# Keeping the gathered source rows of the last edge groups in SBUF from the attention-logit phase to the final aggregation phase

A Trainium2 kernel in raw Bass, reviewed for correctness before it was run.

## The reference

~~~python
import numpy as np
import jax
import jax.numpy as jnp
def _softmax(x, axis=-1):
    return jax.nn.softmax(x, axis=axis)
def _gelu(x):
    return jax.nn.gelu(x, approximate=True)
def _silu(x):
    return jax.nn.silu(x)
def _sigmoid(x):
    return jax.nn.sigmoid(x)
def _layernorm(x, axis=-1, eps=1e-05):
    m = jnp.mean(x, axis=axis, keepdims=True)
    v = jnp.var(x, axis=axis, keepdims=True)
    return (x - m) / jnp.sqrt(v + eps)
def _scatter_add(tgt, idx, src, axis=0):
    return tgt.at[idx].add(src)
def _segment_sum(src, seg, n):
    return jax.ops.segment_sum(src, seg, n)
kernel_name = 'mk_gnn_resnorm_d4_gnn_r32_4f6c92'
def setup_inputs(seed: int=0):
    np.random.seed(seed)
    _w = jnp.asarray
    def _rec_inputs():
        import jax
        import jax.numpy as jnp
        _gk = jax.random.key(seed)
        x = -0.000202 + 1 * jax.random.normal(jax.random.fold_in(_gk, 1), (50000, 128), jnp.float32)
        src = jax.random.randint(jax.random.fold_in(_gk, 2), (25000,), 0, 50000, jnp.int32)
        dst = jnp.minimum((50000 * jax.random.uniform(jax.random.fold_in(_gk, 3), (25000,)) ** 2.0).astype(jnp.int32), 49999)
        _o = jnp.argsort(dst, stable=True)
        src = src[_o]
        dst = dst[_o]
        edge_attr_64 = 0.000189758 + 1.00013 * jax.random.normal(jax.random.fold_in(_gk, 12), (25000, 64), jnp.float32)
        return (x, src, dst, edge_attr_64)
    x, src, dst, edge_attr_64 = _rec_inputs()
    def _L0_gnn_setup():
        import jax, jax.numpy as jnp
        import numpy as np
        N_NODES = 50000
        NEG_SLOPE = 0.2
        def gat_layer(x, W, attn_l, attn_r, bias, src, dst, num_nodes):
            H, D = attn_l.shape
            feat = (x @ W).reshape(num_nodes, H, D)
            el = jnp.sum(feat * attn_l[None], axis=-1)
            er = jnp.sum(feat * attn_r[None], axis=-1)
            e = jax.nn.leaky_relu(el[src] + er[dst], NEG_SLOPE)
            m = jax.ops.segment_max(e, dst, num_segments=num_nodes)
            ee = jnp.exp(e - m[dst])
            s = jax.ops.segment_sum(ee, dst, num_segments=num_nodes)
            alpha = ee / s[dst]
            msg = feat[src] * alpha[:, :, None]
            rst = jax.ops.segment_sum(msg, dst, num_segments=num_nodes)
            return rst + bias.reshape(1, H, D)
        key = jax.random.key(seed)
        ks = jax.random.split(key, 12)
        in_dim, hid, heads, out_dim = (128, 16, 4, 128)
        n_edges = 25000
        x = jax.random.normal(ks[0], (N_NODES, in_dim), dtype=jnp.float32)
        src = jax.random.randint(ks[1], (n_edges,), 0, N_NODES, dtype=jnp.int32)
        dst = jax.random.randint(ks[2], (n_edges,), 0, N_NODES, dtype=jnp.int32)
        sc1 = 1.0 / np.sqrt(in_dim)
        W1 = jax.random.normal(ks[3], (in_dim, heads * hid), dtype=jnp.float32) * sc1
        al1 = jax.random.normal(ks[4], (heads, hid), dtype=jnp.float32) * 0.1
        ar1 = jax.random.normal(ks[5], (heads, hid), dtype=jnp.float32) * 0.1
        b1 = jnp.zeros((heads * hid,), dtype=jnp.float32)
        in2 = heads * hid
        sc2 = 1.0 / np.sqrt(in2)
        W2 = jax.random.normal(ks[6], (in2, out_dim), dtype=jnp.float32) * sc2
        al2 = jax.random.normal(ks[7], (1, out_dim), dtype=jnp.float32) * 0.1
        ar2 = jax.random.normal(ks[8], (1, out_dim), dtype=jnp.float32) * 0.1
        b2 = jnp.zeros((out_dim,), dtype=jnp.float32)
        return {'x': x, 'src': src, 'dst': dst, 'W1': W1, 'al1': al1, 'ar1': ar1, 'b1': b1, 'W2': W2, 'al2': al2, 'ar2': ar2, 'b2': b2}
    _L0_gnn_all = _L0_gnn_setup()
    _L0_gnn_in = {k: v for k, v in _L0_gnn_all.items() if k in ('W1', 'al1', 'ar1', 'b1', 'W2', 'al2', 'ar2', 'b2')}
    del _L0_gnn_all
    def _L1_gnn_setup():
        import jax, jax.numpy as jnp
        import numpy as np
        N = 50000
        E = 20000
        D = 128
        key = jax.random.key(seed)
        k1, k2, k3, k4 = jax.random.split(key, 4)
        x = jax.random.normal(k1, (N, D), dtype=jnp.float32)
        edge_index = jax.random.randint(k2, (2, E), 0, N, dtype=jnp.int64)
        W = jax.random.normal(k3, (D, D), dtype=jnp.float32) * (1.0 / np.sqrt(D))
        b = jax.random.normal(k4, (D,), dtype=jnp.float32) * 0.01
        return {'x': x, 'edge_index': edge_index, 'W': W, 'b': b}
    _L1_gnn_all = _L1_gnn_setup()
    _L1_gnn_in = {k: v for k, v in _L1_gnn_all.items() if k in ('W', 'b')}
    del _L1_gnn_all
    def _L2_gnn_setup():
        import jax, jax.numpy as jnp
        import numpy as np
        NODE_DIM, EDGE_DIM, OUT_DIM = (128, 64, 128)
        N_NODES, N_EDGES = (50000, 25000)
        key = jax.random.key(seed)
        ks = jax.random.split(key, 12)
        x = jax.random.normal(ks[0], (N_NODES, NODE_DIM), dtype=jnp.float32)
        edge_index = jax.random.randint(ks[1], (2, N_EDGES), 0, N_NODES, dtype=jnp.int64)
        edge_attr = jax.random.normal(ks[2], (N_EDGES, EDGE_DIM), dtype=jnp.float32)
        s = 0.05
        W1 = jax.random.normal(ks[3], (NODE_DIM + EDGE_DIM, OUT_DIM), dtype=jnp.float32) * s
        b1 = jnp.zeros((OUT_DIM,), dtype=jnp.float32)
        W2 = jax.random.normal(ks[4], (OUT_DIM, OUT_DIM), dtype=jnp.float32) * s
        b2 = jnp.zeros((OUT_DIM,), dtype=jnp.float32)
        Wm = jax.random.normal(ks[5], (OUT_DIM, OUT_DIM), dtype=jnp.float32) * s
        bm = jnp.zeros((OUT_DIM,), dtype=jnp.float32)
        Wx = jax.random.normal(ks[6], (OUT_DIM, OUT_DIM), dtype=jnp.float32) * s
        bx = jnp.zeros((OUT_DIM,), dtype=jnp.float32)
        Ws = jax.random.normal(ks[7], (OUT_DIM, OUT_DIM), dtype=jnp.float32) * s
        bs = jnp.zeros((OUT_DIM,), dtype=jnp.float32)
        return {'x': x, 'edge_index': edge_index, 'edge_attr': edge_attr, 'W1': W1, 'b1': b1, 'W2': W2, 'b2': b2, 'Wm': Wm, 'bm': bm, 'Wx': Wx, 'bx': bx, 'Ws': Ws, 'bs': bs}
    _L2_gnn_all = _L2_gnn_setup()
    _L2_gnn_in = {k: v for k, v in _L2_gnn_all.items() if k in ('W1', 'b1', 'W2', 'b2', 'Wm', 'bm', 'Wx', 'bx', 'Ws', 'bs')}
    del _L2_gnn_all
    def _L3_gnn_setup():
        import jax, jax.numpy as jnp
        import numpy as np
        N = 50000
        E = 25000
        IN = 128
        H = 1
        C = 128
        NEG_SLOPE = 0.2
        key = jax.random.key(seed)
        k1, k2, k3, k4, k5 = jax.random.split(key, 5)
        x = jax.random.normal(k1, (N, IN), jnp.float32)
        src = jax.random.randint(k2, (E,), 0, N)
        dst = jax.random.randint(k3, (E,), 0, N)
        loops = jnp.arange(N)
        edge_index = jnp.stack([jnp.concatenate([src, loops]), jnp.concatenate([dst, loops])]).astype(jnp.int64)
        W = jax.random.normal(k4, (IN, H * C), jnp.float32) * np.float32(1.0 / np.sqrt(IN))
        att = jax.random.normal(k5, (H, 2 * C), jnp.float32) * np.float32(0.1)
        bias = jnp.zeros((H * C,), jnp.float32)
        return {'x': x, 'edge_index': edge_index, 'W': W, 'att': att, 'bias': bias}
    _L3_gnn_all = _L3_gnn_setup()
    _L3_gnn_in = {k: v for k, v in _L3_gnn_all.items() if k in ('W', 'att', 'bias')}
    del _L3_gnn_all
    return {'x': x, 'src': src, 'dst': dst, 'edge_attr_64': edge_attr_64, 'L0_gnn_W1': _L0_gnn_in['W1'], 'L0_gnn_al1': _L0_gnn_in['al1'], 'L0_gnn_ar1': _L0_gnn_in['ar1'], 'L0_gnn_b1': _L0_gnn_in['b1'], 'L0_gnn_W2': _L0_gnn_in['W2'], 'L0_gnn_al2': _L0_gnn_in['al2'], 'L0_gnn_ar2': _L0_gnn_in['ar2'], 'L0_gnn_b2': _L0_gnn_in['b2'], 'L1_gnn_W': _L1_gnn_in['W'], 'L1_gnn_b': _L1_gnn_in['b'], 'L2_gnn_W1': _L2_gnn_in['W1'], 'L2_gnn_b1': _L2_gnn_in['b1'], 'L2_gnn_W2': _L2_gnn_in['W2'], 'L2_gnn_b2': _L2_gnn_in['b2'], 'L2_gnn_Wm': _L2_gnn_in['Wm'], 'L2_gnn_bm': _L2_gnn_in['bm'], 'L2_gnn_Wx': _L2_gnn_in['Wx'], 'L2_gnn_bx': _L2_gnn_in['bx'], 'L2_gnn_Ws': _L2_gnn_in['Ws'], 'L2_gnn_bs': _L2_gnn_in['bs'], 'L3_gnn_W': _L3_gnn_in['W'], 'L3_gnn_att': _L3_gnn_in['att'], 'L3_gnn_bias': _L3_gnn_in['bias']}
def reference(x, src, dst, edge_attr_64, L0_gnn_W1, L0_gnn_al1, L0_gnn_ar1, L0_gnn_b1, L0_gnn_W2, L0_gnn_al2, L0_gnn_ar2, L0_gnn_b2, L1_gnn_W, L1_gnn_b, L2_gnn_W1, L2_gnn_b1, L2_gnn_W2, L2_gnn_b2, L2_gnn_Wm, L2_gnn_bm, L2_gnn_Wx, L2_gnn_bx, L2_gnn_Ws, L2_gnn_bs, L3_gnn_W, L3_gnn_att, L3_gnn_bias):
    import jax
    import jax.numpy as jnp
    def _L0_gnn_ref(x, src, dst, W1, al1, ar1, b1, W2, al2, ar2, b2):
        import jax, jax.numpy as jnp
        import numpy as np
        N_NODES = 50000
        NEG_SLOPE = 0.2
        def gat_layer(x, W, attn_l, attn_r, bias, src, dst, num_nodes):
            H, D = attn_l.shape
            feat = (x @ W).reshape(num_nodes, H, D)
            el = jnp.sum(feat * attn_l[None], axis=-1)
            er = jnp.sum(feat * attn_r[None], axis=-1)
            e = jax.nn.leaky_relu(el[src] + er[dst], NEG_SLOPE)
            m = jax.ops.segment_max(e, dst, num_segments=num_nodes)
            ee = jnp.exp(e - m[dst])
            s = jax.ops.segment_sum(ee, dst, num_segments=num_nodes)
            alpha = ee / s[dst]
            msg = feat[src] * alpha[:, :, None]
            rst = jax.ops.segment_sum(msg, dst, num_segments=num_nodes)
            return rst + bias.reshape(1, H, D)
        h = gat_layer(x, W1, al1, ar1, b1, src, dst, N_NODES)
        h = jax.nn.elu(h.reshape(N_NODES, -1))
        h = gat_layer(h, W2, al2, ar2, b2, src, dst, N_NODES)
        return h[:, 0, :]
    def _L1_gnn_ref(x, edge_index, W, b):
        import jax, jax.numpy as jnp
        import numpy as np
        N = 50000
        E = 20000
        D = 128
        src = edge_index[0]
        dst = edge_index[1]
        n = x.shape[0]
        deg = jax.ops.segment_sum(jnp.ones((dst.shape[0],), dtype=x.dtype), dst, num_segments=n)
        deg_inv = jnp.where(deg > 0, 1.0 / deg, 0.0)
        edge_weight = deg_inv[dst]
        h = x @ W.T
        msg = h[src] * edge_weight[:, None]
        out = jax.ops.segment_sum(msg, dst, num_segments=n)
        return out + b
    def _L2_gnn_ref(x, edge_index, edge_attr, W1, b1, W2, b2, Wm, bm, Wx, bx, Ws, bs):
        import jax, jax.numpy as jnp
        import numpy as np
        NODE_DIM, EDGE_DIM, OUT_DIM = (128, 64, 128)
        N_NODES, N_EDGES = (50000, 25000)
        num_nodes = x.shape[0]
        src, dst = (edge_index[0], edge_index[1])
        combined = jnp.concatenate([x[dst], edge_attr], axis=-1)
        messages = jax.nn.relu(combined @ W1 + b1) @ W2 + b2
        agg_sum = jax.ops.segment_sum(messages, dst, num_segments=num_nodes)
        count = jax.ops.segment_sum(jnp.ones((messages.shape[0],), dtype=messages.dtype), dst, num_segments=num_nodes)
        agg_mean = agg_sum / jnp.maximum(count, 1.0)[:, None]
        agg_max = jax.ops.segment_max(messages, dst, num_segments=num_nodes)
        agg_max = jnp.where(jnp.isneginf(agg_max), 0.0, agg_max)
        out = agg_mean @ Wm + bm + (agg_max @ Wx + bx) + (agg_sum @ Ws + bs)
        return out
    def _L3_gnn_ref(x, edge_index, W, att, bias):
        import jax, jax.numpy as jnp
        import numpy as np
        N = 50000
        E = 25000
        IN = 128
        H = 1
        C = 128
        NEG_SLOPE = 0.2
        h = (x @ W).reshape(-1, H, C)
        src, dst = (edge_index[0], edge_index[1])
        hi = h[dst]
        hj = h[src]
        alpha = jnp.einsum('ehc,hc->eh', hi, att[:, :C]) + jnp.einsum('ehc,hc->eh', hj, att[:, C:])
        alpha = jax.nn.leaky_relu(alpha, NEG_SLOPE)
        m = jax.ops.segment_max(alpha, dst, num_segments=N)
        m = jnp.where(jnp.isfinite(m), m, 0.0)
        a = jnp.exp(alpha - m[dst])
        s = jax.ops.segment_sum(a, dst, num_segments=N)
        a = a / (s[dst] + 1e-16)
        out = jax.ops.segment_sum(hj * a[:, :, None], dst, num_segments=N)
        return out.reshape(-1, H * C) + bias
    edge_index = jnp.stack([src, dst])
    x = _layernorm(x + _L0_gnn_ref(x, src, dst, L0_gnn_W1, L0_gnn_al1, L0_gnn_ar1, L0_gnn_b1, L0_gnn_W2, L0_gnn_al2, L0_gnn_ar2, L0_gnn_b2), axis=-1)
    x = _layernorm(x + _L1_gnn_ref(x, edge_index, L1_gnn_W, L1_gnn_b), axis=-1)
    x = _layernorm(x + _L2_gnn_ref(x, edge_index, edge_attr_64, L2_gnn_W1, L2_gnn_b1, L2_gnn_W2, L2_gnn_b2, L2_gnn_Wm, L2_gnn_bm, L2_gnn_Wx, L2_gnn_bx, L2_gnn_Ws, L2_gnn_bs), axis=-1)
    x = _layernorm(x + _L3_gnn_ref(x, edge_index, L3_gnn_W, L3_gnn_att, L3_gnn_bias), axis=-1)
    return x
_drawn_inputs = setup_inputs
def setup_inputs(seed=0):
    import zlib
    import numpy as np
    out = dict(_drawn_inputs(seed))
    spreads = {'L0_gnn_b1': (0.0, 0.1),
     'L0_gnn_b2': (0.0, 0.1),
     'L2_gnn_b1': (0.0, 0.384),
     'L2_gnn_b2': (0.0, 0.1),
     'L2_gnn_bm': (0.0, 0.1),
     'L2_gnn_bx': (0.0, 0.1),
     'L2_gnn_bs': (0.0, 0.1),
     'L3_gnn_bias': (0.0, 0.1)}
    factors = {'L0_gnn_al1': 5.143, 'L0_gnn_ar1': 8.0, 'L0_gnn_ar2': 8.0, 'L1_gnn_b': 5.986}
    for name, (base, spread) in spreads.items():
        noise = np.random.default_rng([zlib.crc32(name.encode()), seed]).standard_normal(out[name].shape)
        drawn = base * np.exp(spread * noise) if base else spread * noise
        out[name] = jnp.asarray(drawn.astype(out[name].dtype))
    for name, factor in factors.items():
        out[name] = (out[name] * factor).astype(out[name].dtype)
    return out
~~~

## The kernel before

This version passed the check below.

Parts that the change does not touch are left out, as marked.

~~~python
from contextlib import ExitStack
import concourse.bass as bass
from concourse import mybir
F32 = mybir.dt.float32
BF16 = mybir.dt.bfloat16
F16 = mybir.dt.float16
I32 = mybir.dt.int32
U32 = mybir.dt.uint32
U8 = mybir.dt.uint8
ALU = mybir.AluOpType
ACT = mybir.ActivationFunctionType
X = mybir.AxisListType.X
P = 128
N, E, F = 50000, 25000, 128
HEADS, HID = 4, 16
HF = HEADS * HID
FW = HF + HEADS
XW = FW + 3
PW = XW + HEADS
HW = HF + 1
EF = 64
GT = 4
GE = GT * P
NG = -(-E // GE)
NT = NG * GT
CH = 2 * P
HI = -(-N // P)
NQ = NT * P // CH
EP = NT * P
RING = 4
BODIES = NG // RING
NJ = N // P
NTAIL = N - NJ * P
NQD = 2 * NG
NC = NQD * GT
CN = 5
DQ = 6
QC = 0
Q0 = 18
SKIP = 1 << 16
BIG = 1.0e38
FAR = -3.0e38
EPS = 1e-5
SLOPE = 0.2
assert NG % RING == 1 and NQ * 2 == NT and NJ == (NQD - 1) * GT + 2
def program(nc, x, src, dst, ea, W1, al1, ar1, b1, W2, al2, ar2, b2, L1W, L1b,
            M1, m1, M2, m2, Mm, bm, Mx, bx, Ms, bs, W3, att, b4, out):
    def dram(name, shape, dt=F32):
        return nc.dram_tensor(name, shape, dt, kind="Internal").ap()
    hidden_e = dram("hidden_e", (EP + P, HW))
    srclo_d = dram("srclo_d", (EP,), BF16)
    x1_t = dram("x1_t", (2 * EP, F))
    x3_t = dram("x3_t", (N + EP, F))
    xd_e = dram("xd_e", (NG, P, GT * F))
    xsrc_e = dram("xsrc_e", (NG, P, GT * F))
    x1_e = x1_t[0:EP, :].rearrange("(g p c) f -> g p (c f)", p=P, c=GT)
    x1s_e = x1_t[EP:2 * EP, :].rearrange("(g p c) f -> g p (c f)", p=P, c=GT)
    x3s_e = x3_t[N:N + EP, :].rearrange("(g p c) f -> g p (c f)", p=P, c=GT)
# ... lines 59 to 63 left out
    with ExitStack() as ctx:
        def sb(name, shape, dt=F32):
            return ctx.enter_context(nc.sbuf_tensor(name, shape, dt))
        def sem(name):
            return ctx.enter_context(nc.semaphore(name))
        bank = [ctx.enter_context(nc.psum_tensor(f"bank{n}", [P, 512], F32)) for n in range(8)]
# ... lines 70 to 88 left out
        BB = sb("BB", [P, 16])
# ... lines 90 to 127 left out
        SRC, DST, FIRST, HID = range(4)
# ... lines 129 to 141 left out
        MX = part(2, 2 * GE).rearrange("p (s e) -> p s e", s=2)
# ... lines 143 to 155 left out
        G = sb("G", [P, 2, GE])
        z = sb("z", [P, 2, GT, F])
        hT = sb("hT", [P, 2, 3, GE])
        zz = z[:, :, :, :].rearrange("p s t f -> p (s t f)")
        before, after, raw, tmpw = zz[:, 0:NQ], zz[:, NQ:2 * NQ], zz[:, 2 * P:3 * P], zz[:, 3 * P:4 * P]
        hcol = zz[0:HF, 4 * P:5 * P]
        srclo = zz[:, 5 * P:6 * P].bitcast(BF16)
        blocks = [t.rearrange("p n -> p n") for t in (
            msg[:, :, :, :].rearrange("p s t f -> p (s t f)"), G[:, :, :].rearrange("p s e -> p (s e)"),
            z[:, :, :, :].rearrange("p s t f -> p (s t f)"), xload[:, :, :, :].rearrange("p s t f -> p (s t f)"),
            outf[:, 0:2, :].rearrange("p s e -> p (s e)"), outf[:, 2:4, :].rearrange("p s e -> p (s e)"),
            big[:, NT * FW:NT * FW + 2 * GE],
            xT[:, 0, :, :].rearrange("p n e -> p (n e)"), xT[:, 1, :, :].rearrange("p n e -> p (n e)"),
            hT[:, 0, 0:2, :].rearrange("p n e -> p (n e)"), hT[:, 1, 0:2, :].rearrange("p n e -> p (n e)"))]
        wide = [blocks[n].rearrange("p (h c) -> p h c", h=HEADS) for n in (0, 1, 2, 9, 4, 5, 6)]
        kf = [t.rearrange("p (k f) -> p k f", f=F) for t in blocks]
        dq = hT[:, :, :, :].rearrange("p s n e -> p (s n) e").rearrange("p k (t f) -> p k t f", f=F)
        dqf = hT[:, :, :, :].rearrange("p s n e -> p (s n) e")
        dxT = msg[:, :, :, :].rearrange("p s t f -> p s (t f)")
        stat = xlast[:, 0:2 * NC].rearrange("p (c n) -> p c n", n=2)
        cross = sb("cross", [P, NC, CN])
        est = sb("est", [P, NT, 2])
        ecov = sb("ecov", [P, NT, CN])
        alpha3, found = dlo[:, :], dhi
        sd = sb("sd", [P, GT])
        epsc = sb("epsc", [P, 1])
        stats = sb("stats", [P, 3 * GT, 6])
        mv = sb("mv", [P, 1, GT, 2])
        rn = sb("rn", [P, 2, GT, 2])
        dots = sb("dots", [P, GT, 2])
        logit, own = feat[:, :, HF:HF + 1], feat[:, :, HF + 1]
        alpha = sb("alpha", [P, NT, HEADS])
        carry = sb("carry", [P, 4, HEADS])
        R1 = G
        brow = xlast[0:1, 0:GE]
        zf, Gf = (t.rearrange("p s e -> p (s e)") for t in (z[:, :, :, :].rearrange("p s t f -> p s (t f)"), G[:, :, :]))
        xTf = xT[:, :, :, :].rearrange("p s n e -> p (s n e)")
        ohlo = [xloadf.rearrange("p r e -> p (r e)").bitcast(BF16)[:, n * GE:(n + 1) * GE].rearrange("p (c n) -> p c n", n=P)
                for n in range(4)]
        ohhi = [t.bitcast(BF16)[:, 0:GT * HI].rearrange("p (c n) -> p c n", n=HI)
                for t in (zf, Gf, blocks[4], blocks[5])]
        alpha4 = xTf[:, 3 * GE:3 * GE + NC]
        hist = xTf[:, 4 * HI:5 * HI]
        mcols = [xTf[:, n * HI:(n + 1) * HI] for n in range(4)]
        bits = hT[:, :, :, :].rearrange("p s n e -> p (s n e)").bitcast(BF16)
        oht = [bits[:, n * GE:(n + 1) * GE] for n in range(3)]
        slb = [bits[:, (3 + n) * GE:(4 + n) * GE] for n in range(4)]
        picked = msg[:, :, :, :].rearrange("p s t f -> p (s t f)").bitcast(BF16)[:, 0:GT * HI].rearrange("p (c n) -> p c n", n=HI)
        cvf = cv[:, :, :].rearrange("p n c -> p (n c)")
        etemps = [cvf[:, n * NT:(n + 1) * NT] for n in range(4)]
        ntemps = [cvf[:, 4 * NT + n * NC:4 * NT + (n + 1) * NC] for n in range(4)]
# ... lines 207 to 220 left out
        SHARED = {
# ... lines 222 to 237 left out
        def shared(name):
# ... lines 239 to 246 left out
            for t, per in users.items():
                if t == tag:
                    return "g_" + kind + slot, start
                start += per * uses
        def wait(eng, name, n):
            sem_name, start = shared(name)
            eng.wait_ge(sem_of(sem_name), n + start)
            if eng is nc.sync and not isinstance(n, int):
                pause(eng)
        def pause(eng):
            pass
        phases = {}
# ... lines 259 to 264 left out
        def need(eng, name, n, per=1):
            if n > 0:
                wait(eng, name, n * per)
        def skip():
            pass
# ... lines 270 to 282 left out
        def count(eng, name, i, j, lag=0, per=1):
            n = RING * i + j + 1 - lag
            if isinstance(n, int) and n <= 0:
                return
            wait(eng, name, n * per)
        def slot_done(eng, name, i, j, per, lag=0):
            n = i + 1 - lag
            if isinstance(n, int) and n <= 0:
                return
            wait(eng, f"{name}{j}", n * per)
        class Chain:
            done = 0
# ... lines 295 to 302 left out
            def link(self, ins):
                self.do(ins)
                self.hold()
        def four(g):
            return bass.ds(g * GT, GT)
        def col(v):
# ... lines 309 to 311 left out
        FULL = E // CH
        REST = E - FULL * CH
        PREP_PE = {name: n + 1 for n, name in enumerate(['endrows', 'degc', 'wt', 'bt', 'm3', 'wa', 'bb', 'hrow0'])}
        PREP_DVE = {name: n + 1 for n, name in enumerate(['ends', 'links', 'tomake', 'biasc', 'attb', 'bcols'])}
# ... lines 316 to 548 left out
        LOADS = 26
        def at_tiles(step):
            for g in range(NG):
                step(g // RING, g % RING)
        def gather(pool, to, table, kind, g, done):
            for c in range(GT):
                nc.gpsimd.indirect_dma_start(
                    to(c), None, table, bass.IndirectOffsetOnAxis(ap=idx[:, kind, (g + 1) * GT + c:(g + 1) * GT + c + 1].bitcast(U32), axis=0)
                ).then_inc(done, 16)
        def scatter(pool, frm, table, kind, g, done):
            for c in range(GT):
                nc.gpsimd.indirect_dma_start(
# ... lines 561 to 589 left out
                    .then_inc(S("e_rm" if masked else tag + "_st"), 1)
            return stage
        def norm_mask(v):
            def stage(i, j):
                s = j % 2
                count(v, "e_rm", i, j)
                v.tensor_tensor(rn[:, s], rn[:, s], lastR[:, four(RING * i + j)].unsqueeze(2).to_broadcast([P, GT, 2]),
                                ALU.mult).then_inc(S("e_st"), 1)
            return stage
        def norm_sqrt(a, tag, i, j):
            count(a, tag + "_var", i, j)
            nc.scalar.activation(sd[:, 0:GT], mv[:, 0, 0:GT, 1], ACT.Sqrt, bias=epsc[:]).then_inc(S(tag + "_sd"), 1)
        def norm_apply(frm, to, sc):
            for k in range(GT):
                ins = nc.scalar.activation(to[:, k, :], frm[:, k, :], ACT.Identity,
                                           bias=sc[:, k, 1:2], scale=sc[:, k, 0:1])
            return ins
        Q = slice(0, NQ)
        def softmax_tensor(pe, turn, nh, lg, work, spread):
            ee, fs, bs_ = work[3], work[4], work[5]
            fm, bm_ = work[1], work[2]
            if spread is not None:
                kind = spread[0]
                link = linkf if kind is first else linkb
                at = slice(CH - 1, CH) if kind is first else slice(0, 1)
                for r in range(2):
                    ins = nc.tensor.transpose(bank[2][Q, r * P:(r + 1) * P],
                                              own[:, :].rearrange("p (q r) -> p r q", r=2)[:, r, :], ident[:])
                ins.then_inc(S("sm_own"), 1)
                pe.wait_ge(S("sm_ownscan"), turn)
                nc.tensor.matmul(bank[3][Q, 0:1], link[Q, :], work[6][Q, 0, at],
                                 start=True, stop=True).then_inc(S("sm_owncarry"), 1)
            for r in range(2):
                for h in range(nh):
                    ins = nc.tensor.transpose(bank[r][Q, h * P:(h + 1) * P],
                                              lg.rearrange("p (q r) h -> p r h q", r=2)[:, r, h, :], ident[:])
            ins.then_inc(S("sm_lg"), 1)
            pe.wait_ge(S("sm_max"), turn + 1)
            for h in range(nh):
                nc.tensor.transpose(bank[4][Q, h * NQ:(h + 1) * NQ], fm[Q, h, CH - 1:CH].to_broadcast([NQ, NQ]),
# ... lines 630 to 632 left out
            ins.then_inc(S("sm_maxrow"), 1)
            pe.wait_ge(S("sm_sum"), turn + 1)
            nc.tensor.matmul(bank[6][Q, 0:nh], linkf[Q, :], fs[Q, :, CH - 1], start=True, stop=True)
            nc.tensor.matmul(bank[6][Q, nh:2 * nh], linkb[Q, :], bs_[Q, :, 0], start=True, stop=True) \
                .then_inc(S("sm_sumcarry"), 1)
            pe.wait_ge(S("sm_alpha"), turn + 1)
            for r in range(2):
                for h in range(nh):
                    ins = nc.tensor.transpose(bank[r][:, h * NQ:(h + 1) * NQ], ee[Q, h, r * P:(r + 1) * P],
                                              ident[Q, 0:NQ])
            ins.then_inc(S("sm_back"), 1)
        def softmax_vector(v, turn, nh, work, spread, guard, to):
            c = Chain(v)
            lg, fm, bm_, ee, fs, bs_, tot = (work[n] for n in range(7))
            def flat(t):
                return t[Q].rearrange("p h c -> p (h c)")
            def scans(to, keep, frm, ini, op0, op1, rev):
                for h in range(nh):
                    o, d0, d1 = to[Q, h, :], keep[Q, :], frm[Q, h, :]
# ... lines 652 to 656 left out
            if spread is not None:
                kind = spread[0]
                keep, edge = (keepf, head) if kind is first else (keepb, tail)
                v.wait_ge(S("sm_own"), turn)
                c.link(v.tensor_tensor(work[7][Q, 0, :], bank[2][Q, 0:CH], kind[Q, :], ALU.mult))
                d0, d1, o = keep[Q, :], work[7][Q, 0, :], work[6][Q, 0, :]
# ... lines 663 to 665 left out
                v.sem_inc(S("sm_ownscan"), 1)
                v.wait_ge(S("sm_owncarry"), turn)
                c.link(v.tensor_copy(carry[Q, 3, 0:1], bank[3][Q, 0:1]))
                c.link(v.scalar_tensor_tensor(work[7][Q, 0, :], edge[Q, :], carry[Q, 3, 0:1], work[6][Q, 0, :],
                                              ALU.mult, ALU.add))
            v.wait_ge(S("sm_lg"), turn + 1)
            for r in range(2):
                o = lg[Q, :, r * P:(r + 1) * P]
# ... lines 674 to 683 left out
            v.sem_inc(S("sm_max"), 1)
            v.wait_ge(S("sm_maxrow"), turn + 1)
            for n, pen, b in ((0, linkbp, 4), (1, linkfp, 5)):
                for h in range(nh):
# ... lines 688 to 699 left out
            v.sem_inc(S("sm_centred"), 1)
            v.wait_ge(S("sm_exp"), turn + 1)
            scans(fs, keepf, ee, 0.0, ALU.mult, ALU.add, False)
            scans(bs_, keepb, ee, 0.0, ALU.mult, ALU.add, True)
# ... lines 704 to 706 left out
            c.link(v.tensor_tensor(flat(tot), flat(tot), flat(bs_), ALU.add))
            v.wait_ge(S("sm_sumcarry"), turn + 1)
            c.link(v.tensor_copy(carry[Q, 2, 0:nh], bank[6][Q, 0:nh]))
            c.link(v.tensor_copy(carry[Q, 3, 0:nh], bank[6][Q, nh:2 * nh]))
# ... lines 711 to 719 left out
            v.sem_inc(S("sm_alpha"), 1)
            v.wait_ge(S("sm_back"), turn + 1)
            for r in range(2):
                c.do(v.tensor_copy(to.rearrange("p (q r) h -> p r h q", r=2)[:, r, :, :],
                                   bank[r][:, 0:nh * NQ].rearrange("p (h q) -> p h q", h=nh)))
            c.hold()
        def softmax_scalar(a, turn, nh, work):
            a.wait_ge(S("sm_centred"), turn + 1)
            nc.scalar.activation(work[3][Q].rearrange("p h c -> p (h c)"), work[0][Q].rearrange("p h c -> p (h c)"),
                                 ACT.Exp).then_inc(S("sm_exp"), 1)
# ... lines 730 to 827 left out
        def a_scalar(a):
# ... lines 829 to 832 left out
            def columns(g):
                s, j = g % 2, g % RING
                gathered(a, "a", g, 2 * GT * 16)
                a.dma_start(edge_row(xd_e, g), ringf[:, j, 1, :]).then_inc(S(f"a_out{j}"), 16)
                need(a, "a_tr", g + 1)
                need(a, "a_mm", g - 1)
# ... lines 839 to 841 left out
            def feats(g):
# ... lines 843 to 845 left out
                nc.scalar.activation(ecov[:, four(g), 0:3], o[:, :, FW:XW], ACT.Copy)
                nc.scalar.activation(alpha[:, four(g), :], o[:, :, XW:PW], ACT.Copy).then_inc(S("a_feat"), 1)
            for g in range(NG + 1):
                if g < NG:
# ... lines 850 to 854 left out
            for j in range(RING):
                wait(a, f"a_out{j}", 16 * (BODIES + (j == 0)))
        def a_vector(v):
            def build(n):
# ... lines 859 to 899 left out
            v.tensor_copy(hist, bank[1][:, 0:HI]).then_inc(S("hist"), 1)
            wait(v, "a_feat", NG)
            v.tensor_tensor(feat[:, :, HF:FW], feat[:, :, HF:FW], alpha[:], ALU.add)
        def rates_vector(v, steps, tag, cov, mom, alpha_, scale, temp):
# ... lines 904 to 937 left out
                return step
            return [layer(n) for n in range(steps)]
        def rates_scalar(a, steps, tag, temp):
            var, root = temp[0], temp[3]
            def layer(n):
                def step():
                    a.wait_ge(S(tag + "_rvar"), n + 1)
                    nc.scalar.activation(root, var, ACT.Sqrt, bias=epsc[:]).then_inc(S(tag + "_root"), 1)
                return step
            return [layer(n) for n in range(steps)]
        def edge_row(t, g):
            return t[bass.ds(g, 1)].rearrange("a p f -> (a p) f")
        def weigh(v, i, j, frm, width, heads, rev=False):
            s = j % 2
            g = RING * i + j
            if rev:
                g = NG - 1 - g
            if frm is None:
                slot_done(v, "h_xs", i, j, 16)
                pause(v)
                rowsv = ring[:, j, 0, :, 0:width]
            else:
                rowsv = frm[:, four(g), 0:width]
            o = msg[:, s, :, 0:width]
            if heads > 1:
                d = width // heads
                return v.tensor_tensor(o.rearrange("p t (h d) -> p t h d", h=heads),
                                       rowsv.rearrange("p t (h d) -> p t h d", h=heads),
                                       alpha[:, four(g), 0:heads].unsqueeze(3).to_broadcast([P, GT, heads, d]),
                                       ALU.mult)
            return v.tensor_tensor(o, rowsv, alpha[:, four(g), 0:1].to_broadcast([P, GT, width]), ALU.mult)
        def next_of(i, j):
            return (i, j + 1) if j + 1 < RING else (i + 1, 0)
        def scan_sum(v, tag, i, j, width, src_ap, dst_t, rev=False, op=None, c=None):
            s = j % 2
            g = RING * i + j
            m = cont[0:width, bass.ds(g * GE, GE)]
            o = dst_t[0:width, s, :]
            start = isinstance(i, int) and i == 0 and j == 0
# ... lines 977 to 979 left out
            return v.tensor_tensor_scan(o, m, src_ap, ini, ALU.mult, ALU.add)
        def weighing(v, tag, frm, width, heads, rev=False):
            def stage(i, j):
                count(v, tag + "_tr", i, j, 2)
                pause(v)
                weigh(v, i, j, frm, width, heads, rev).then_inc(S(tag + "_msg"), 1)
            return stage
        def scanning(v, tag, width, rev=False):
            def stage(i, j):
                s = j % 2
# ... lines 990 to 992 left out
                count(v, "b_exp" if tag == "b" else tag + "_mm", i, j, 2)
                scan_sum(v, tag, i, j, width, bank[s][0:width, :], G, rev).then_inc(S(tag + "_scan"), 1)
            return stage
        def map_table(v):
# ... lines 997 to 1020 left out
        def b_vector(v):
# ... lines 1022 to 1027 left out
            pipeline(v, [(-1, weighing(v, "b", feat, HF, HEADS)), (2, join), (0, scanning(v, "b", HF))],
                     [rates_vector(v, 3, "e", ecov, est, alpha3, est, etemps)[0], map_table(v)])
        def turning(pe, tag, width):
            def stage(i, j):
                s = j % 2
# ... lines 1033 to 1055 left out
        def b_scalar(a):
# ... lines 1057 to 1065 left out
            def rows(i, j):
# ... lines 1067 to 1070 left out
                nc.scalar.activation(outf[:, j, 0:GT * HW].rearrange("p (c f) -> p c f", f=HW), ps[:, :, 0:HW],
                                     ACT.Copy).then_inc(S("b_row"), 1)
                nc.scalar.activation(own[:, four(RING * i + j)], ps[:, :, HW], ACT.Copy).then_inc(S("b_er"), 1)
            pipeline(a, [(0, split), (2, rows)], [rates_scalar(a, 3, "e", etemps)[0], skip])
        def b_pool(pool):
            nc.gpsimd.memset(xload[:], 0.0).then_inc(S("b_zero"), 1)
        def b_sync(sp):
            sp.wait_ge(S("b_zero"), 1)
# ... lines 1079 to 1215 left out
        def c_scalar(a):
            def apply(g):
                need(a, "c_z", g + 1)
                slot_done(a, "c_out", g // RING, g % RING, 16, 1)
                norm_apply(z[:, g % 2], outr[:, g % RING], est[:, four(g), :]).then_inc(S("c_row"), 1)
            def copy(g):
                gathered(a, "c", g, GT * 16)
# ... lines 1223 to 1245 left out
        def c_sync(sp):
            sp.wait_ge(S("srclo_out"), 16)
            def load(g):
# ... lines 1249 to 1251 left out
                need(sp, "c_z", g - 1)
                sp.dma_start(xloadf[:, g % 2, :], edge_row(xsrc_e, g)).then_inc(S(f"c_ld{g % 2}"), 16)
            def store(g):
                need(sp, "c_row", g + 1)
                sp.dma_start(edge_row(x1s_e, g), outf[:, g % RING, :]).then_inc(S(f"c_out{g % RING}"), 16)
            def node_load(q):
                need(sp, "o_x", q - 2)
# ... lines 1259 to 1271 left out
            for s in range(3):
                if QC:
                    sp.wait_ge(S(f"o_out{s}"), 32 * len(range(s, QC, 3)))
            for j in range(RING):
                wait(sp, f"c_out{j}", 16 * (BODIES + (j == 0)))
        def attend_vector(v, tag, frm, width, rev):
            if width < P:
                v.memset(G[width:width + 1, :, :], 1.0).then_inc(S(tag + "_ones"), 1)
            else:
                v.tensor_copy(brow.rearrange("p (t f) -> p t f", f=F), bias[0:1, 3:4, :].to_broadcast([1, GT, F])) \
                    .then_inc(S(tag + "_ones"), 1)
            def residual(i, j):
                s = j % 2
                count(v, tag + "_mm", i, j)
                wait(v, f"{tag}_ld{s}", 16 * (2 * i + j // 2 + 1))
                count(v, tag + "_row", i, j, 2)
                v.tensor_tensor(z[:, s], bank[2 + s][:].rearrange("p (t f) -> p t f", f=F), xload[:, s], ALU.add) \
                    .then_inc(S(tag + "_z"), 1)
            pipeline(v, [(0, scanning(v, tag, width, rev)), (2, norm_rate(v, tag)),
                         (-1, weighing(v, tag, frm, width, 1, rev)), (2, norm_shift(v, tag)), (1, residual),
                         (1, norm_stats(v, tag)), (1, norm_var(v, tag))])
        def attend_tensor(pe, tag, width, W, b):
            def project(i, j):
                s = j % 2
# ... lines 1296 to 1303 left out
                ins.then_inc(S(tag + "_mm"), 1)
            wait(pe, tag + "_ones", 1)
            pipeline(pe, [(0, turning(pe, tag, width)), (1, project)])
        def attend_scalar(a, tag, stored):
# ... lines 1308 to 1313 left out
            groups(a, step)
        def attend_pool(pool, tag, table, kind, rev):
            def step(i, j):
                g = RING * i + j
                count(pool, tag + "_row", i, j)
                scatter(pool, lambda c: outr[:, j, c, :], table, kind, NG - 1 - g if rev else g, S(f"{tag}_sc{j}"))
            at_tiles(step)
            for j in range(RING):
                wait(pool, f"{tag}_sc{j}", GT * 16 * (BODIES + (j == 0)))
        def linear_sync(sp, tag, table, to, rev, used, more=None, also=()):
            def load(i, j):
                s = j % 2
                g = RING * i + j
                count(sp, tag + used, i, j, 2)
                sp.dma_start(xloadf[:, s, :], edge_row(table, NG - 1 - g if rev else g)) \
                    .then_inc(S(f"{tag}_ld{s}"), 16)
            def rows(i, j):
                g = RING * i + j
                count(sp, tag + "_msg", i, j, RING)
                sp.dma_start(ringf[:, j, 0, :], edge_row(more, NG - 1 - g if rev else g)) \
                    .then_inc(S(f"{tag}_xs{j}"), 16)
            def store(i, j):
                g = RING * i + j
                count(sp, tag + "_row", i, j)
                sp.dma_start(edge_row(to, NG - 1 - g if rev else g), outf[:, j, :]).then_inc(S(f"{tag}_out{j}"), 16)
            if more is None:
                pipeline(sp, [(0, load), (3, store)] + list(also))
            else:
                pipeline(sp, [(-1, rows), (1, load)])
            if to is not None:
                for j in range(RING):
                    wait(sp, f"{tag}_out{j}", 16 * (BODIES + (j == 0)))
        def e_pool(pool):
            def step(i, j):
                count(pool, "e_tr", i, j, RING)
                gather(pool, lambda c: ring[:, j, 0, c, :], x1_t, X1I, RING * i + j, S(f"e_in{j}"))
            at_tiles(step)
        def e_tensor(pe):
            def turn(i, j):
                s = j % 2
                slot_done(pe, "e_in", i, j, GT * 16)
# ... lines 1355 to 1371 left out
            def local(i, j):
                g = RING * i + j
                s = g % 2
                wait(pe, f"s_ld{g % 4}", 16 * (g // 4 + 1))
                need(pe, "s_ecT", g + 1)
                need(pe, "s_row", g - 1)
# ... lines 1378 to 1381 left out
        def e_local_sync(sp):
            def load(i, j):
                g = RING * i + j
                need(sp, "s_mm", g - 3)
                sp.dma_start(dqf[:, g % 4, :], edge_row(xsrc_e, g)).then_inc(S(f"s_ld{g % 4}"), 16)
            def store(i, j):
                g = RING * i + j
                need(sp, "s_row", g + 1)
                sp.dma_start(edge_row(x3s_e, g), dxT[:, g % 2, :]).then_inc(S(f"s_out{g % 2}"), 16)
            return (0, load), (3, store)
        def e_vector(v):
            def residual(i, j):
                s = j % 2
                g = RING * i + j
                count(v, "e_mm", i, j)
                wait(v, f"e_ld{s}", 16 * (2 * i + j // 2 + 1))
                count(v, "e_row", i, j, 2)
                for k in range(GT):
# ... lines 1400 to 1411 left out
        def e_scalar(a):
# ... lines 1413 to 1423 left out
            def local(i, j):
                g = RING * i + j
                need(a, "s_mm", g + 1)
                if g >= 2:
                    wait(a, f"s_out{g % 2}", 16 * (g // 2))
                for k in range(GT):
                    ins = nc.scalar.activation(dxT[:, g % 2, k * F:(k + 1) * F], bank[5 + g % 2][:, k * F:(k + 1) * F],
# ... lines 1431 to 1434 left out
        def f_sync(sp):
# ... lines 1436 to 1438 left out
            def load(i, j):
# ... lines 1440 to 1444 left out
                if isinstance(i, int) and i == 0 and j == 0:
                    full = (E - (NG - 1) * GE) // P
                    base = (NG - 1) * GE
                    wait(sp, "f_pad", 1)
                    sp.dma_start(eaR[:, s, 0:full, :], ea[base:base + full * P, :].rearrange("(c p) f -> p c f", p=P)) \
                        .then_inc(S(f"f_ea{s}"), 16)
# ... lines 1451 to 1547 left out
        def f_vector(v):
            v.memset(eaR[:, 0], 0.0).then_inc(S("f_pad"), 1)
            def scale(i, j):
                norm_rate(v, "f")(i, j)
                norm_shift(v, "f")(i, j)
            def spread(i, j):
                start = isinstance(i, int) and i == 0 and j == 0
                if start:
# ... lines 1556 to 1582 left out
                    .then_inc(S("f_max"), 1)
            def columns(i, j):
                s = j % 2
                count(v, "f_mm2", i, j)
                count(v, "f_back", i, j, 2)
                v.scalar_tensor_tensor(bT2[:, s, :], bank[5][:], m3c[:], X2T[:, j, :], ALU.add, ALU.add) \
                    .then_inc(S("f_bT"), 1)
            def residual(i, j):
                s = j % 2
                count(v, "f_back", i, j)
                count(v, "f_zA", i, j)
                count(v, "f_row", i, j, 2)
                v.tensor_tensor(z[:, s], bank[7][:].rearrange("p (t f) -> p t f", f=F), zA[:, s], ALU.add) \
                    .then_inc(S("f_z"), 1)
            pipeline(v, [(3, scale), (-1, spread), (0, penalty), (0, totals), (2, residual), (2, norm_stats(v, "f")),
                         (2, norm_var(v, "f")), (1, columns)])
        def g_pool(pool):
            def step(i, j):
                slot_done(pool, "g_out", i, j, 16, 1)
                count(pool, "g_dot", i, j, RING)
                gather(pool, lambda c: ring[:, j, 0, c, :], x3_t, X3I, RING * i + j, S(f"g_in{j}"))
            at_tiles(step)
        def g_vector(v):
            c = Chain(v)
            def step(g):
                j, s = g % RING, g % 2
                wait(v, f"g_ld{s}", 16 * (g // 2 + 1))
                gathered(v, "g", g, GT * 16)
                for n in range(2):
                    for k in range(GT):
                        frm = ring[:, j, 0, k, :] if n else xload[:, s, k, :]
                        c.do(v.tensor_tensor_reduce(msg[:, n, k, :], frm, attb[:, n, :], 1.0, 0.0, ALU.mult, ALU.add,
                                                    dots[:, k, n:n + 1]))
                c.hold()
                v.tensor_copy(own[:, four(g)], dots[:, 0:GT, 0])
                v.tensor_copy(logit[:, four(g), 0], dots[:, 0:GT, 1]).then_inc(S("g_dot"), 1)
                need(v, "g_dot", g + 1)
            def summed(q):
                node_sum(v, q, oq[(q - QC) % 4], bank[2 + q % 4])
            for g in range(NG):
                for q in turns(g):
                    if q - 1 >= QC:
                        summed(q - 1)
                step(g)
            summed(NQD - 1)
        def turns(g):
            n = NQD - QC
            return range(QC + g * n // NG, QC + (g + 1) * n // NG)
        def g_tensor(pe):
            def factors(q):
                need(pe, "o_cT", q - 1)
                if q == 0:
                    pe.wait_ge(S("n_scaled"), 1)
                nc.tensor.transpose(bank[q % 2][0:GT * CN, 0:P], node_factors(q), ident[:]).then_inc(S("o_tr"), 1)
# ... lines 1637 to 1646 left out
        def g_scalar(a):
            for q in range(QC, NQD):
# ... lines 1649 to 1651 left out
                nc.scalar.activation(ecT[q % 4], bank[q % 2][0:GT * CN, 0:P], ACT.Copy).then_inc(S("o_cT"), 1)
                a.wait_ge(S(f"dq{k % DQ}"), 32 * (k // DQ + 1 + len(range(k % DQ, NQD, DQ))))
                if k >= 4:
                    a.wait_ge(S(f"go_out{k % 4}"), 32 * (k // 4))
                node_rows(a, q, dqf[:, k % DQ, :], oq[k % 4])
        def g_sync(sp):
            def load(g):
                s = g % 2
                need(sp, "g_dot", g - 1)
                sp.dma_start(xloadf[:, s, :], edge_row(x3_e, g)).then_inc(S(f"g_ld{s}"), 16)
            def node_load(q):
                k = q - QC
                need(sp, "o_x", q - DQ + 1)
                quad_load(sp, q, dq[:, k % DQ], S(f"dq{k % DQ}"))
            def node_store(q):
                need(sp, "o_row", q + 1)
                quad_store(sp, q, oq[(q - QC) % 4], S(f"go_out{(q - QC) % 4}"))
            for q in range(QC, QC + 4):
                node_load(q)
            load(0)
            load(1)
            for g in range(NG):
                for q in turns(g):
                    if q + 4 < NQD:
                        node_load(q + 4)
                gathered(sp, "g", g, GT * 16)
                sp.dma_start(edge_row(xs_e, g), ringf[:, g % RING, 0, :]).then_inc(S(f"g_out{g % RING}"), 16)
                if g + 2 < NG:
                    load(g + 2)
                for q in turns(g):
                    if q - 2 >= QC:
                        node_store(q - 2)
            node_store(NQD - 2)
            node_store(NQD - 1)
            for j in range(RING):
                wait(sp, f"g_out{j}", 16 * (BODIES + (j == 0)))
            for s in range(4):
                sp.wait_ge(S(f"go_out{s}"), 32 * len(range(s, NQD - QC, 4)))
        block = ctx.enter_context(nc.Block())
        @block.sync
        def _(sp):
            prep_sync(sp)
            assert prep_sync.loads == LOADS
            barrier(sp)
            a_sync(sp)
            barrier(sp)
            b_sync(sp)
            barrier(sp)
            c_sync(sp)
            barrier(sp)
            barrier(sp)
            linear_sync(sp, "d", xd_e, x1_e, False, "_z")
            barrier(sp)
            linear_sync(sp, "e", x1_e, x2_e, False, "_z", also=e_local_sync(sp))
            for s in range(2):
                sp.wait_ge(S(f"s_out{s}"), 16 * len(range(s, NG, 2)))
            barrier(sp)
            f_sync(sp)
# ... lines 1710 to 1728 left out
            barrier(pool)
            attend_pool(pool, "f", x3_n, FIRST, True)
            barrier(pool)
            g_pool(pool)
            barrier(pool)
            attend_pool(pool, "h", out, FIRST, True)
            barrier(pool)
        @block.tensor
        def _(pe):
            prep_tensor(pe)
            barrier(pe)
            a_tensor(pe)
            barrier(pe)
            softmax_tensor(pe, 0, HEADS, feat[:, :, HF:FW], wide, None)
            b_tensor(pe)
            barrier(pe)
            c_tensor(pe)
            barrier(pe)
            softmax_tensor(pe, 1, 1, logit[:, :, 0:1], slim, (last,))
            barrier(pe)
            attend_tensor(pe, "d", HF, W2_s, 0)
            barrier(pe)
            e_tensor(pe)
            barrier(pe)
            f_tensor(pe)
            barrier(pe)
            g_tensor(pe)
            barrier(pe)
            softmax_tensor(pe, 2, 1, logit[:, :, 0:1], slim, (first,))
            attend_tensor(pe, "h", P, W3_s, 1)
            barrier(pe)
        @block.scalar
        def _(a):
            prep_scalar(a)
            barrier(a)
            a_scalar(a)
            barrier(a)
            softmax_scalar(a, 0, HEADS, wide)
            b_scalar(a)
            barrier(a)
            c_scalar(a)
            barrier(a)
            softmax_scalar(a, 1, 1, slim)
            barrier(a)
            attend_scalar(a, "d", True)
            barrier(a)
            e_scalar(a)
# ... lines 1776 to 1807 left out
_INS = ['x', 'src', 'dst', 'edge_attr_64', 'L0_gnn_W1', 'L0_gnn_al1', 'L0_gnn_ar1', 'L0_gnn_b1', 'L0_gnn_W2',
# ... lines 1809 to 1811 left out
def kernel(**inputs):
# ... lines 1813 to 1818 left out
    for name in _INS:
        a = _np.ascontiguousarray(inputs[name])
        arrays[f"in_{name}_dram"] = a
        args.append(nc.dram_tensor(f"in_{name}_dram", a.shape, _mybir.dt.from_np(a.dtype), kind="ExternalInput").ap())
    args.append(nc.dram_tensor("out_0_dram", (N, F), _mybir.dt.float32, kind="ExternalOutput").ap())
# ... lines 1824 to 1827 left out
~~~

## The change

The last layer gathers the source row of every edge to compute logits, stores those rows to DRAM and loads them again in reverse order for the weighted sum. This version reuses the large buffer that held `feat`, which is idle by then, to keep the last `NR` groups of gathered rows on chip. Only the earlier groups still go out to `xs_e` and come back. The logits and the destination terms of the last layer move from `feat` columns into unused columns of `alpha`, and the gather queue may run further ahead for groups that have a place of their own.

~~~diff
--- before.py
+++ after.py
@@ -36,8 +36,9 @@
 CN = 5
 DQ = 6
 QC = 0
 Q0 = 18
+NR = (NT * FW + 2 * GE) // GE
 SKIP = 1 << 16
 BIG = 1.0e38
 FAR = -3.0e38
 EPS = 1e-5
@@ -171,8 +172,9 @@
         kf = [t.rearrange("p (k f) -> p k f", f=F) for t in blocks]
         dq = hT[:, :, :, :].rearrange("p s n e -> p (s n) e").rearrange("p k (t f) -> p k t f", f=F)
         dqf = hT[:, :, :, :].rearrange("p s n e -> p (s n) e")
         dxT = msg[:, :, :, :].rearrange("p s t f -> p s (t f)")
+        keptrows = big[:, 0:NR * GE].rearrange("p (g t f) -> p g t f", t=GT, f=F)
         stat = xlast[:, 0:2 * NC].rearrange("p (c n) -> p c n", n=2)
         cross = sb("cross", [P, NC, CN])
         est = sb("est", [P, NT, 2])
         ecov = sb("ecov", [P, NT, CN])
@@ -184,8 +186,9 @@
         rn = sb("rn", [P, 2, GT, 2])
         dots = sb("dots", [P, GT, 2])
         logit, own = feat[:, :, HF:HF + 1], feat[:, :, HF + 1]
         alpha = sb("alpha", [P, NT, HEADS])
+        logit4, own4 = alpha[:, :, 1:2], alpha[:, :, 2]
         carry = sb("carry", [P, 4, HEADS])
         R1 = G
         brow = xlast[0:1, 0:GE]
         zf, Gf = (t.rearrange("p s e -> p (s e)") for t in (z[:, :, :, :].rearrange("p s t f -> p s (t f)"), G[:, :, :]))
@@ -604,9 +607,9 @@
                 ins = nc.scalar.activation(to[:, k, :], frm[:, k, :], ACT.Identity,
                                            bias=sc[:, k, 1:2], scale=sc[:, k, 0:1])
             return ins
         Q = slice(0, NQ)
-        def softmax_tensor(pe, turn, nh, lg, work, spread):
+        def softmax_tensor(pe, turn, nh, lg, work, spread, own=None):
             ee, fs, bs_ = work[3], work[4], work[5]
             fm, bm_ = work[1], work[2]
             if spread is not None:
                 kind = spread[0]
@@ -952,11 +955,11 @@
             g = RING * i + j
             if rev:
                 g = NG - 1 - g
             if frm is None:
-                slot_done(v, "h_xs", i, j, 16)
-                pause(v)
-                rowsv = ring[:, j, 0, :, 0:width]
+                if g < NG - NR:
+                    v.wait_ge(S(f"h_xs{j}"), 16 * len(range(j, RING * i + j + 1, RING)[(NR - j + RING - 1) // RING:]))
+                rowsv = g_rows(g)[:, :, 0:width] if g >= NG - NR else ring[:, j, 0, :, 0:width]
             else:
                 rowsv = frm[:, four(g), 0:width]
             o = msg[:, s, :, 0:width]
             if heads > 1:
@@ -1328,9 +1331,12 @@
                 sp.dma_start(xloadf[:, s, :], edge_row(table, NG - 1 - g if rev else g)) \
                     .then_inc(S(f"{tag}_ld{s}"), 16)
             def rows(i, j):
                 g = RING * i + j
-                count(sp, tag + "_msg", i, j, RING)
+                if g < NR:
+                    return
+                if g >= NR + RING:
+                    count(sp, tag + "_msg", i, j, RING)
                 sp.dma_start(ringf[:, j, 0, :], edge_row(more, NG - 1 - g if rev else g)) \
                     .then_inc(S(f"{tag}_xs{j}"), 16)
             def store(i, j):
                 g = RING * i + j
@@ -1597,26 +1603,31 @@
             pipeline(v, [(3, scale), (-1, spread), (0, penalty), (0, totals), (2, residual), (2, norm_stats(v, "f")),
                          (2, norm_var(v, "f")), (1, columns)])
         def g_pool(pool):
             def step(i, j):
-                slot_done(pool, "g_out", i, j, 16, 1)
-                count(pool, "g_dot", i, j, RING)
-                gather(pool, lambda c: ring[:, j, 0, c, :], x3_t, X3I, RING * i + j, S(f"g_in{j}"))
+                g = RING * i + j
+                to = g_rows(g)
+                if g < NG - NR:
+                    slot_done(pool, "g_out", i, j, 16, 1)
+                count(pool, "g_dot", i, j, RING if g < NG - NR else 2 * RING)
+                gather(pool, lambda c: to[:, c, :], x3_t, X3I, g, S(f"g_in{j}"))
             at_tiles(step)
+        def g_rows(g):
+            return ring[:, g % RING, 0] if g < NG - NR else keptrows[:, g - (NG - NR)]
         def g_vector(v):
             c = Chain(v)
             def step(g):
                 j, s = g % RING, g % 2
                 wait(v, f"g_ld{s}", 16 * (g // 2 + 1))
                 gathered(v, "g", g, GT * 16)
                 for n in range(2):
                     for k in range(GT):
-                        frm = ring[:, j, 0, k, :] if n else xload[:, s, k, :]
+                        frm = g_rows(g)[:, k, :] if n else xload[:, s, k, :]
                         c.do(v.tensor_tensor_reduce(msg[:, n, k, :], frm, attb[:, n, :], 1.0, 0.0, ALU.mult, ALU.add,
                                                     dots[:, k, n:n + 1]))
                 c.hold()
-                v.tensor_copy(own[:, four(g)], dots[:, 0:GT, 0])
-                v.tensor_copy(logit[:, four(g), 0], dots[:, 0:GT, 1]).then_inc(S("g_dot"), 1)
+                v.tensor_copy(own4[:, four(g)], dots[:, 0:GT, 0])
+                v.tensor_copy(logit4[:, four(g), 0], dots[:, 0:GT, 1]).then_inc(S("g_dot"), 1)
                 need(v, "g_dot", g + 1)
             def summed(q):
                 node_sum(v, q, oq[(q - QC) % 4], bank[2 + q % 4])
             for g in range(NG):
@@ -1673,19 +1684,20 @@
             for g in range(NG):
                 for q in turns(g):
                     if q + 4 < NQD:
                         node_load(q + 4)
-                gathered(sp, "g", g, GT * 16)
-                sp.dma_start(edge_row(xs_e, g), ringf[:, g % RING, 0, :]).then_inc(S(f"g_out{g % RING}"), 16)
+                if g < NG - NR:
+                    gathered(sp, "g", g, GT * 16)
+                    sp.dma_start(edge_row(xs_e, g), ringf[:, g % RING, 0, :]).then_inc(S(f"g_out{g % RING}"), 16)
                 if g + 2 < NG:
                     load(g + 2)
                 for q in turns(g):
                     if q - 2 >= QC:
                         node_store(q - 2)
             node_store(NQD - 2)
             node_store(NQD - 1)
             for j in range(RING):
-                wait(sp, f"g_out{j}", 16 * (BODIES + (j == 0)))
+                wait(sp, f"g_out{j}", 16 * len(range(j, NG - NR, RING)))
             for s in range(4):
                 sp.wait_ge(S(f"go_out{s}"), 32 * len(range(s, NQD - QC, 4)))
         block = ctx.enter_context(nc.Block())
         @block.sync
@@ -1743,9 +1755,9 @@
             b_tensor(pe)
             barrier(pe)
             c_tensor(pe)
             barrier(pe)
-            softmax_tensor(pe, 1, 1, logit[:, :, 0:1], slim, (last,))
+            softmax_tensor(pe, 1, 1, logit[:, :, 0:1], slim, (last,), own)
             barrier(pe)
             attend_tensor(pe, "d", HF, W2_s, 0)
             barrier(pe)
             e_tensor(pe)
@@ -1753,9 +1765,9 @@
             f_tensor(pe)
             barrier(pe)
             g_tensor(pe)
             barrier(pe)
-            softmax_tensor(pe, 2, 1, logit[:, :, 0:1], slim, (first,))
+            softmax_tensor(pe, 2, 1, logit4, slim, (first,), own4)
             attend_tensor(pe, "h", P, W3_s, 1)
             barrier(pe)
         @block.scalar
         def _(a):
~~~

## The check

The check is the build for the chip, then a run in the instruction-level simulator with its race detector on. The run must end, and the outputs must be finite and agree with the reference within bounds. The ways it can end:

A. it passes
B. a data race: two accesses to the same memory (SBUF, PSUM or DRAM) that nothing orders, a PSUM bank conflict among them
C. a semaphore race: a wait that different increments can meet, or an increment or clear that is not ordered with a wait and can change what the wait sees
D. deadlock or hang: instructions wait on each other for ever, whether the build finds the cycle, the simulator stops, or the run times out
E. NaN or inf turns up in an output or on the way
F. wrong values: finite, but they differ from the reference by more than the check allows
G. a read of memory that was never written or still holds another tile's data, or an access out of bounds
H. the build refuses the kernel: no space, an operand or instruction that the hardware rules do not allow, or a check of the builder such as low-precision accumulation
I. the chip stops the program with an error

## The review, before the run

**Sizes.** NG = 49, NT = 196 and FW = 68, so NR = (13328 + 1024) // 512 = 28 and NG − NR = 21. `keptrows` takes `big[:, 0:14336]`. `blocks[6]` already slices `big` up to 14352, so it is in bounds. Groups 21..48 map to entries 0..27, and all are written.

**Overlay on `feat`.** If `feat` is the head of `big`, `keptrows` overwrites the old `logit` and `own`. Phase g now writes `own4` and `logit4`, and turn 2 of `softmax_tensor` receives both. Turn 1 still gets `own`, and turn 0 has `spread` None. The softmax result should land in `alpha` column 0, while the new columns are 1 and 2. PE reads them before `sm_lg`, and the copy back follows `sm_back`. Safe.

`slim` is not shown. If one of its areas lay in `blocks[6]`, turn 2 would overwrite kept entries 26 and 27 and give wrong values. `oq` and `cv` are also hidden. This is a smaller risk.

**Phase h.** Reversed position p uses edge group 48 − p, so p < 28 is exactly the kept set. `rows` skips p < 28 and loads 28..31 into ring slots that are free after the barrier. From p = 32 it waits `h_msg` ≥ p − 3, so the earlier reader of the slot has finished.

In `weigh`, `(NR - j + RING - 1) // RING` is 7 for j = 0..3. The first waits on `h_xs{j}` are therefore 16, at p = 28..31, which matches the increments. The direct `S(...)` wait drops any shared-semaphore offset, but only h is seen to use an `xs` kind, so the offset is probably zero.

**`xs_e` and `g_out`.** Groups 0..20 are stored, and h reads back exactly 20 down to 0. The final waits are 6 stores on slot 0 and 5 on the others, matching the issues. No visible later phase uses an `out` count whose offset would move.

**`g_in{j}` in phase g.** This is the place that deserves the least trust. There are still only four gather semaphores, picked by g % 4, and each group adds 4 × 16 = 64.

Before the change, group g waited for `g_dot` ≥ g − 3 and for the store of g − 4. Both readers of `g_in{j}`, VectorE and SP, had therefore passed their wait for g − 4 before g could increment the same semaphore.

Now a kept group waits only for `g_dot` with lag `2 * RING`, and the `g_out` wait is gone. Take group 21:

- It needs `g_dot` ≥ 21 + 1 − 8 = 14. Pool has already seen 17 from group 20's wait, so groups 0..16 are done.
- Group 17 need not be done. It uses `g_in1`, and both VectorE and SP wait for 5 × 64 = 320 in the phase's own counting.
- Group 21 may be issued at once, and its gathers add another 64 to `g_in1`.
- 256 from groups 1, 5, 9 and 13, plus any 64 from groups 17 and 21 together, meets the 320.

The wait no longer identifies group 17's data. VectorE could read `ring[:, 1, 0]` and SP could store it to `xs_e` before the gather lands. The same holds for each later pair g − 4 and g up to group 48. Only the buffers became separate, not the semaphores. Returning to lag `RING` alone would order VectorE's wait.

Issue on one Pool queue does not repair this. The Trainium skill's page "DMA: Bandwidth & Descriptors" says that a DMA's sixteen engines finish independently. It also says that two DMAs in flight on one semaphore can let a wait pass early, and it asks for one semaphore per in-flight slot. The visible parts of the kernel follow that rule elsewhere (`dq`, `s_ld`, `go_out`, `_sc`). A detector that treats completions on one queue as ordered would let this pass.

**Deadlock.** The waits were only loosened, and pipeline order is unchanged. No cycle seen.

**Numerics and build.** The arithmetic and dtypes are the same. The strided `alpha` views replace strided `feat` views of the same rank.

Chances: A 30%, B 6%, C 48%, D 3%, E 1%, F 8%, G 2%, H 2%, I 0%.

Forecast: C.

## The result

The version failed with a semaphore race.

~~~text
SemaphoreRace: SP (I-1997) waits for semaphore $121 g_in1 >= 3392, which can be met by Pool (I-6039) (incremented it to 3344), Pool (I-6042) (incremented it to 3360), Pool (I-6045) (incremented it to 3376), Pool (I-6048) (incremented it to 3392) and also by Pool (I-6094) (incremented it to 3408), Pool (I-6097) (incremented it to 3424), Pool (I-6100) (incremented it to 3440), Pool (I-6103) (incremented it to 3456): on hardware the wait may pass after either.
~~~

## The repair

A later version passed the same check. Against the failing version:

~~~diff
--- before.py
+++ after.py
@@ -1600,21 +1600,21 @@
                 count(v, "f_row", i, j, 2)
                 v.tensor_tensor(z[:, s], bank[7][:].rearrange("p (t f) -> p t f", f=F), zA[:, s], ALU.add) \
                     .then_inc(S("f_z"), 1)
             pipeline(v, [(3, scale), (-1, spread), (0, penalty), (0, totals), (2, residual), (2, norm_stats(v, "f")),
                          (2, norm_var(v, "f")), (1, columns)])
         def g_pool(pool):
             def step(i, j):
                 g = RING * i + j
                 to = g_rows(g)
-                if g < NG - NR:
+                if g < NG - NR + RING:
                     slot_done(pool, "g_out", i, j, 16, 1)
-                count(pool, "g_dot", i, j, RING if g < NG - NR else 2 * RING)
+                count(pool, "g_dot", i, j, RING)
                 gather(pool, lambda c: to[:, c, :], x3_t, X3I, g, S(f"g_in{j}"))
             at_tiles(step)
         def g_rows(g):
             return ring[:, g % RING, 0] if g < NG - NR else keptrows[:, g - (NG - NR)]
         def g_vector(v):
             c = Chain(v)
             def step(g):
                 j, s = g % RING, g % 2
                 wait(v, f"g_ld{s}", 16 * (g // 2 + 1))
~~~

## Why

The fault is in `g_pool`. The failing version changed its two back-pressure lines to `if g < NG - NR:` around `slot_done(pool, "g_out", i, j, 16, 1)`, and to `count(pool, "g_dot", i, j, RING if g < NG - NR else 2 * RING)`. The gathers still signal `S(f"g_in{j}")`, one of four semaphores chosen by g % 4. The kept groups received buffers of their own but no semaphores of their own.

The numbers in the message can be tied to trips. With NG = 49 and NR = 28, groups 0..20 are stored and 21..48 are kept. One group is four gathers of 16, so 64 counts. The increments to 3344, 3360, 3376 and 3392 are one group, and 3408 to 3456 are the next group on the same semaphore.

In `g_sync`, SP now waits on gathers only for groups below 21. On slot 1 these are 1, 5, 9, 13 and 17, and only 17 is followed by a kept group, 21. Group 17 is the fifth, so its wait is for 320 above the start of the phase, which puts the start at 3072. The visible uses give the same figure: slot 1 has 12 groups, and phases a, c and e add 12 × 128 + 12 × 64 + 12 × 64 = 3072. The `SHARED` table and `gathered` are left out, so this sum supports the reading but does not read it off the table.

The order of events is as follows.

1. Pool waits `g_dot` ≥ 17 for group 20, so groups 0..16 have been reduced.
2. For group 21 it needs only `g_dot` ≥ 14, already met, and no `g_out` count.
3. Pool may therefore issue group 21 while SP has not passed its wait for group 17. Counts from either group can bring `g_in1` to 3392, which is what the tool objects to.

Each of the repair's two changed conditions puts later increments behind a different reader's wait.

- **`if g < NG - NR + RING:`** makes groups 21..24 wait for the store of group g − 4. For group 21, i = 5, so the wait is `g_out1` ≥ 80, the stores of 1, 5, 9, 13 and 17. SP issues a store only after its gather wait, so SP's wait for 17 is over before group 21 increments. This line removes the reported pair.
- **`count(pool, "g_dot", i, j, RING)`** makes group g wait for `g_dot` ≥ g − 3, so VectorE has passed its wait for g − 4. It protects VectorE's waits, which the message does not name.

The bound `NG - NR + RING` cannot be larger. Groups 17..20 are the last that SP waits for. Group 25 would ask for a sixth store on slot 1, and only five are issued.

This is a cure and not a silencing. Each increment that could stand in for an earlier group is now ordered behind the waits of both readers. The price is that the gather queue no longer runs more than `RING` groups ahead.

The rest of the change stands unaltered in the passing version, `keptrows`, `logit4` and `own4`, the `own` argument, the skips in `rows` and `weigh`, and the final `g_out` counts among it.

The evidence does not show whether either changed line alone would pass (not run). By the counts, the first alone leaves VectorE's waits for kept groups open.

## On a chip

It could do harm on a chip, though none was run. The Trainium skill's page "DMA: Bandwidth & Descriptors" says a DMA's engines finish independently, and that with two DMAs in flight on one semaphore a wait can pass early; it reports stale reads observed on trn2. By the code, SP could then store to `xs_e`, and VectorE reduce, rows of group 17's ring slot that had not all landed.

## The review in hindsight

The review was right, down to the semaphore and the pair of groups. The deciding step was to separate two things that the old waits did at once: "Only the buffers became separate, not the semaphores." It then put numbers on it: group 21 needs `g_dot` ≥ 14 while Pool is known to have seen only 17, so group 17 may be open, with its readers still waiting for 320 on `g_in1`. The message's 3392 is that 320 above a start of 3072.

It also foresaw part of the repair: "Returning to lag `RING` alone would order VectorE's wait". The later version also adds the `g_out` wait for the groups that follow 17..20.

One sentence is too broad. "The same holds for each later pair g − 4 and g up to group 48" follows a description of both VectorE and SP, but from the pair 21 and 25 onward SP has no gather wait and the rows lie in `keptrows`. Only VectorE's wait is open there. The new `if g < NG - NR:` in `g_sync` shows it.

## What to carry to other kernels

When a change gives data separate buffers so that a producer can run further ahead, count the semaphores as well: a back-pressure wait that protected a buffer may also have kept two rounds of increments on one semaphore apart. For each `wait_ge` on that semaphore, check that the next round is issued only once the previous round's increments are known to have landed, or only after every engine that waits for the previous round has passed its wait. At a boundary where one reader drops out, check, for each group that reuses a semaphore on which the reader's last waits stand, that the producer still waits on that reader or knows from another wait that the counted increments have landed. Here the repair waits on SP for `RING` more groups, and the next group would have waited for a store that this phase does not issue.
